# A change to a kernel

A Trainium2 kernel in raw Bass. Each change is traced through the code before it is run; then its result is given, and at the end why.

## The inputs

The reference program's inputs, by name, type and shape:

~~~text
r_white_indices: int32 [2048, 30]
r_black_indices: int32 [2048, 30]
L0_rec_ft_w: float32 [512, 4476]
L0_rec_w1: float32 [512, 1024]
L0_rec_b1: float32 [512]
L0_rec_w2: float32 [256, 512]
L0_rec_b2: float32 [256]
L0_rec_w3: float32 [128, 256]
L0_rec_b3: float32 [128]
L0_rec_wo: float32 [1, 128]
L0_rec_bo: float32 [1]
~~~

## The kernel

This version passes the check below.

~~~python
import concourse.bass as bass
from concourse import mybir
from contextlib import ExitStack
SIDES = 2
ACTIVE = 30
FEATURES = 4476
HIDDEN = 512
BATCH = 2048
TILE = 128
HIGHS = -(-FEATURES // TILE)
PADDED = HIGHS * TILE
CHUNK = 512
PAIRS = BATCH // CHUNK
ROWS = 4
CHAINS = 3
GATHERED = CHAINS * TILE // SIDES
COUNTED = CHUNK - GATHERED
QUADS = COUNTED // ROWS
ALL_QUADS = SIDES * PAIRS * QUADS
INDEX_PART = (ALL_QUADS - QUADS) // 2
PAIRS_OF_INDICES = ROWS * ACTIVE
GROUP = 4
GROUPS = QUADS // GROUP
COUNTS = HIGHS * ROWS
COUNT_STRIDE = 256
UNIT_TILES = HIDDEN // TILE
SECTIONS = 5
SECTION = HIGHS // SECTIONS
SECTION_COLUMNS = SECTION * TILE
RING = 5
H1 = 512
H2 = 256
H3 = 128
MAX_FLOAT_EXPONENT_PAIR = 254
SCALED_EXPONENT = 14
def nnue_kernel(nc, indices, gather_indices, code_table, unit_matrix, ft_w, feature_rows, w1, w2, w3, biases, bo, out):
    F32, F16, I32 = mybir.dt.float32, mybir.dt.float16, mybir.dt.int32
    ALU, ACT, AX = mybir.AluOpType, mybir.ActivationFunctionType, mybir.AxisListType
    ctx = ExitStack()
    with ctx:
        def sb(name, shape, dt):
            return ctx.enter_context(nc.sbuf_tensor(name, shape, dt))
        def pb(name, shape, dt):
            return ctx.enter_context(nc.psum_tensor(name, shape, dt))
        def sem(name):
            return ctx.enter_context(nc.semaphore(name))
        weights = sb("weights", [TILE, 2, HIGHS, HIDDEN], F16)
        multihot_region = sb("multihot_region", [TILE, (HIGHS * COUNTED * (SIDES - 1) + 2 * 2 * PADDED)], F16)
        multihot = [multihot_region[:, HIGHS * COUNTED * i:HIGHS * COUNTED * (i + 1)]
                    .rearrange("p (k n) -> p k n", n=COUNTED) for i in range(SIDES)]
        mlp_region = sb("mlp_region", [TILE, 8 * H1 + 4 * H2 + 2 * H3], F32)
        hidden_region = sb("hidden_region", [TILE, H1 // TILE + SIDES * UNIT_TILES, CHUNK], F32)
        hidden1 = hidden_region[:, 0:H1 // TILE, :]
        hidden0 = hidden_region[:, H1 // TILE:, :]
        small_region = sb("small_region", [TILE, 2 * 2 * SECTION_COLUMNS], F16)
        high_hot = sb("high_hot", [PAIRS_OF_INDICES, RING, COUNTS, GROUP], F16)
        low_hot = sb("low_hot", [PAIRS_OF_INDICES, RING, TILE, GROUP], F16)
        high = sb("high", [PAIRS_OF_INDICES, ALL_QUADS], F16)
        low = sb("low", [PAIRS_OF_INDICES, ALL_QUADS], F16)
        codes = sb("codes", [PAIRS_OF_INDICES, COUNTS + TILE, GROUP], F16)
        high_codes = codes[:, 0:COUNTS, :]
        low_codes = codes[:, COUNTS:COUNTS + TILE, :]
        section_largest = sb("section_largest", [TILE, UNIT_TILES, SECTIONS], F32)
        largest = sb("largest", [TILE, UNIT_TILES], F32)
        power = sb("power", [TILE, UNIT_TILES], I32)
        unscale = sb("unscale", [TILE, UNIT_TILES], F32)
        scale = sb("scale", [TILE, UNIT_TILES], F32)
        bias = sb("bias", [TILE, 8], F32)
        bias_out = sb("bias_out", [1, 1], F32)
        listed = sb("listed", [TILE, PAIRS, CHAINS, ACTIVE], I32)
        equal = sb("equal", [TILE, CHAINS, ACTIVE, ACTIVE - 1], F16)
        repeated = sb("repeated", [TILE, CHAINS, ACTIVE], F16)
        rows_wanted = sb("rows_wanted", [TILE, CHAINS, ACTIVE], I32)
        sums = [sb(f"sums{chain}", [TILE, HIDDEN], F32) for chain in range(CHAINS)]
        unit_matrix32 = sb("unit_matrix32", [TILE, TILE], F32)
        hidden_words = hidden_region[:, :, :].rearrange("p k n -> p (k n)")
        stages = [hidden_words[:, hidden_words.shape[1] - PADDED:]]
        stages += [multihot_region[:, HIGHS * COUNTED + 2 * PADDED * i:HIGHS * COUNTED + 2 * PADDED * (i + 1)]
                   .bitcast(F32) for i in range(2)]
        stages += [mlp_region[:, 0:PADDED]]
        w1_sb = mlp_region[:, 0:8 * H1].rearrange("p (k n) -> p k n", n=H1)
        w2_sb = mlp_region[:, 8 * H1:8 * H1 + 4 * H2].rearrange("p (k n) -> p k n", n=H2)
        w3_sb = mlp_region[:, 8 * H1 + 4 * H2:].rearrange("p (k n) -> p k n", n=H3)
        index = hidden_words[0:PAIRS_OF_INDICES, 0:ALL_QUADS].bitcast(I32)
        high_int = hidden_words[0:PAIRS_OF_INDICES, ALL_QUADS:ALL_QUADS + INDEX_PART].bitcast(I32)
        identity_at = hidden_words.shape[1] - PADDED - TILE // 2
        identity = hidden_words[:, identity_at:identity_at + TILE // 2].bitcast(F16)
        assert ALL_QUADS + INDEX_PART <= identity_at and identity_at + TILE // 2 <= H1 // TILE * CHUNK
        split = small_region[:, :].rearrange("p (s h n) -> p s h n", s=2, h=2)
        hidden2 = small_region[:, 0:2 * 2 * CHUNK].bitcast(F32).rearrange("p (k n) -> p k n", n=CHUNK)
        hidden3 = small_region[:, 4 * CHUNK:6 * CHUNK].bitcast(F32)
        scores = hidden2[0:1, 0, :]
        transform_banks = pb("transform", [TILE, 2, CHUNK], F32)
        transform = transform_banks[:, :, 0:COUNTED]
        counts = pb("counts", [TILE, 2, GROUP, COUNT_STRIDE], F32)
        layer = pb("layer", [TILE, 2, CHUNK], F32)
        turned = [layer[:, i, :].bitcast(F16)[:, 0:SECTION_COLUMNS] for i in range(2)]
        index_loaded = sem("index_loaded")
        codes_loaded = sem("codes_loaded")
        identity_loaded = sem("identity_loaded")
        first_stage_loaded = [sem(f"first_stage{s}_loaded") for s in range(SECTIONS)]
        stage_loaded = [None] + [sem(f"stage{m}_loaded") for m in range(1, UNIT_TILES)]
        mlp_loaded = sem("mlp_loaded")
        bias_loaded = sem("bias_loaded")
        pad_cleared = sem("pad_cleared")
        index_steps = sem("index_steps")
        onehots_ready = sem("onehots_ready")
        counted = sem("counted")
        multihot_ready = sem("multihot_ready")
        maxima_found = sem("maxima_found")
        scale_steps = sem("scale_steps")
        listed_loaded = sem("listed_loaded")
        equal_cleared = sem("equal_cleared")
        repeat_steps = sem("repeat_steps")
        rows_ready = sem("rows_ready")
        gathered = [sem(f"gathered{chain}") for chain in range(CHAINS)]
        sums_turned = sem("sums_turned")
        sums_clipped = sem("sums_clipped")
        high_split = sem("high_split")
        low_split = sem("low_split")
        pool_split = sem("pool_split")
        section_scaled = sem("section_scaled")
        high_turned = sem("high_turned")
        low_turned = sem("low_turned")
        high_placed = sem("high_placed")
        low_placed = sem("low_placed")
        transform_done = sem("transform_done")
        transform_read = sem("transform_read")
        hidden0_ready = sem("hidden0_ready")
        layer_done = sem("layer_done")
        layer_read = sem("layer_read")
        stored = sem("stored")
        LAYER_BANKS = H1 // TILE + H2 // TILE + H3 // TILE + 1
        def wait_low_split(engine, n):
            if n > 0:
                engine.wait_ge(low_split, vector_splits(n))
            if n in POOL_SECTIONS:
                engine.wait_ge(pool_split, POOL_SECTIONS.index(n) + 1)
        block = ctx.enter_context(nc.Block())
        @block.sync
        def _(sp):
            sp.dma_start(index, indices).then_inc(index_loaded, 16)
            for s in range(SECTIONS):
                columns = slice(s * SECTION_COLUMNS, min((s + 1) * SECTION_COLUMNS, FEATURES))
                sp.dma_start(stages[0][:, columns], ft_w[0:TILE, columns]).then_inc(first_stage_loaded[s], 16)
            for m in range(1, UNIT_TILES):
                sp.dma_start(stages[m][:, 0:FEATURES], ft_w[m * TILE:(m + 1) * TILE, :])\
                    .then_inc(stage_loaded[m], 16)
            sp.dma_start(listed[:, :, :, :], gather_indices).then_inc(listed_loaded, 16)
            sp.wait_ge(high_split, UNIT_TILES * SECTIONS)
            wait_low_split(sp, UNIT_TILES * SECTIONS - 1)
            sp.dma_start(w1_sb, w1).then_inc(mlp_loaded, 16)
            sp.dma_start(w2_sb, w2).then_inc(mlp_loaded, 16)
            sp.dma_start(w3_sb, w3).then_inc(mlp_loaded, 16)
            with sp.Fori(0, PAIRS) as pair:
                sp.wait_ge(layer_read, LAYER_BANKS * pair + LAYER_BANKS)
                sp.dma_start(out[0:1, bass.ds(pair * CHUNK, CHUNK)], scores).then_inc(stored, 16)
            sp.wait_ge(stored, 16 * PAIRS)
        @block.gpsimd
        def _(pool):
            for stage in stages:
                nc.gpsimd.memset(stage[:, FEATURES:PADDED], 0.0).then_inc(pad_cleared, 1)
            nc.gpsimd.memset(equal[:, :, :, :], 0.0).then_inc(equal_cleared, 1)
            nc.gpsimd.memset(unit_matrix32[:, :], 0.0).then_inc(equal_cleared, 1)
            pool.wait_ge(equal_cleared, 2)
            nc.gpsimd.affine_select(out=unit_matrix32[:, :], in_=unit_matrix32[:, :], compare_op=ALU.not_equal,
                                    fill=1.0, base=0, pattern=[[-1, TILE]], channel_multiplier=1)\
                .then_inc(equal_cleared, 1)
            for i, n in enumerate(POOL_SECTIONS):
                m, s = divmod(n, SECTIONS)
                section = stages[m][:, s * SECTION_COLUMNS:(s + 1) * SECTION_COLUMNS]
                pool.wait_ge(high_split, n + 1)
                nc.gpsimd.tensor_scalar(section, section, scale[:, m:m + 1], 1.0, ALU.mult, ALU.mult)\
                    .then_inc(section_scaled, 1)
                pool.wait_ge(section_scaled, i + 1)
                if n >= 2:
                    pool.wait_ge(low_turned, n - 1)
                nc.gpsimd.tensor_tensor(split[:, n % 2, 1, :], section, split[:, n % 2, 0, :],
                                        ALU.subtract).then_inc(pool_split, 1)
            with pool.Fori(0, PAIRS) as pair:
                pool.wait_ge(rows_ready, pair + 1)
                for j in range(ACTIVE):
                    for chain in range(CHAINS):
                        if j:
                            pool.wait_ge(gathered[chain], 16 * ACTIVE * pair + 16 * j)
                        pool.nop(nofuse=True)
                        nc.gpsimd.indirect_dma_start(
                            out=sums[chain][:, :], out_offset=None, in_=feature_rows,
                            in_offset=bass.IndirectOffsetOnAxis(ap=rows_wanted[:, chain, j:j + 1], axis=0),
                            compute_op=ALU.add if j else ALU.bypass).then_inc(gathered[chain], 16)
        @block.vector
        def _(dve):
            def split_indices(part, first, size):
                quads = slice(first, first + size)
                to = slice(0, size)
                nc.vector.tensor_scalar(high_int[:, to], index[:, quads], 7, None,
                                        ALU.arith_shift_right).then_inc(index_steps, 1)
                dve.wait_ge(index_steps, 3 * part + 1)
                nc.vector.tensor_copy(high[:, quads], high_int[:, to]).then_inc(index_steps, 1)
                dve.wait_ge(index_steps, 3 * part + 2)
                nc.vector.scalar_tensor_tensor(out=low[:, quads], in0=high[:, quads], scalar=-float(TILE),
                                               in1=index[:, quads], op0=ALU.mult, op1=ALU.add)\
                    .then_inc(index_steps, 1)
                dve.wait_ge(index_steps, 3 * part + 3)
            def compare(group, slot, ring_full=True):
                if ring_full:
                    dve.wait_ge(counted, group - (RING - 1))
                quads = bass.ds(group * GROUP, GROUP)
                nc.vector.tensor_tensor(
                    high_hot[:, slot, :, :], high_codes,
                    high[:, quads].unsqueeze(1).to_broadcast([PAIRS_OF_INDICES, COUNTS, GROUP]), ALU.is_equal)
                nc.vector.tensor_tensor(
                    low_hot[:, slot, :, :], low_codes,
                    low[:, quads].unsqueeze(1).to_broadcast([PAIRS_OF_INDICES, TILE, GROUP]), ALU.is_equal)\
                    .then_inc(onehots_ready, 1)
            def section_maximum(m, s):
                if m == 0:
                    dve.wait_ge(first_stage_loaded[s], 16)
                else:
                    dve.wait_ge(stage_loaded[m], 16)
                dve.wait_ge(pad_cleared, m + 1)
                nc.vector.tensor_reduce(section_largest[:, m, s:s + 1],
                                        stages[m][:, s * SECTION_COLUMNS:(s + 1) * SECTION_COLUMNS], AX.X,
                                        ALU.max, apply_absolute_value=True).then_inc(maxima_found, 1)
            def weight_scale(m):
                dve.wait_ge(maxima_found, SECTIONS * (m + 1))
                column = slice(m, m + 1)
                nc.vector.tensor_reduce(largest[:, column], section_largest[:, m, :], AX.X, ALU.max)\
                    .then_inc(scale_steps, 1)
                dve.wait_ge(scale_steps, 4 * m + 1)
                nc.vector.tensor_scalar(power[:, column], largest[:, column].bitcast(I32), 0xFF << 23, None,
                                        ALU.bitwise_and).then_inc(scale_steps, 1)
                dve.wait_ge(scale_steps, 4 * m + 2)
                nc.vector.tensor_scalar(unscale[:, column].bitcast(I32), power[:, column],
                                        float((SCALED_EXPONENT + 1) << 23), float(SCALED_EXPONENT << 23),
                                        ALU.max, ALU.subtract).then_inc(scale_steps, 1)
                dve.wait_ge(scale_steps, 4 * m + 3)
                nc.vector.tensor_scalar(scale[:, column].bitcast(I32), unscale[:, column].bitcast(I32),
                                        -1.0, float(MAX_FLOAT_EXPONENT_PAIR << 23),
                                        ALU.mult, ALU.add).then_inc(scale_steps, 1)
                dve.wait_ge(scale_steps, 4 * m + 4)
            def split_low(n):
                m, s = divmod(n, SECTIONS)
                if n in POOL_SECTIONS:
                    return
                dve.wait_ge(high_split, n + 1)
                if n >= 2:
                    dve.wait_ge(low_turned, n - 1)
                nc.vector.scalar_tensor_tensor(
                    out=split[:, n % 2, 1, :], in0=stages[m][:, s * SECTION_COLUMNS:(s + 1) * SECTION_COLUMNS],
                    scalar=scale[:, m:m + 1], in1=split[:, n % 2, 0, :],
                    op0=ALU.mult, op1=ALU.subtract).then_inc(low_split, 1)
            def place_low(n):
                m, s = divmod(n, SECTIONS)
                dve.wait_ge(low_turned, n + 1)
                nc.vector.tensor_copy(weights[:, 1, s * SECTION:(s + 1) * SECTION, m * TILE:(m + 1) * TILE],
                                      turned[1].rearrange("p (k n) -> p k n", n=TILE))\
                    .then_inc(low_placed, 1)
            def find_rows(pair):
                for d in range(1, ACTIVE):
                    last = nc.vector.tensor_tensor(
                        equal[:, :, d:ACTIVE, d - 1], listed[:, bass.ds(pair, 1), :, d:ACTIVE].squeeze(1),
                        listed[:, bass.ds(pair, 1), :, 0:ACTIVE - d].squeeze(1), ALU.is_equal)
                last.then_inc(repeat_steps, 1)
                dve.wait_ge(repeat_steps, 2 * pair + 1)
                nc.vector.tensor_reduce(repeated[:, :, :], equal[:, :, :, :], AX.X, ALU.max)\
                    .then_inc(repeat_steps, 1)
                dve.wait_ge(repeat_steps, 2 * pair + 2)
                nc.vector.scalar_tensor_tensor(
                    out=rows_wanted[:, :, :], in0=repeated[:, :, :], scalar=float(FEATURES),
                    in1=listed[:, bass.ds(pair, 1), :, :].squeeze(1), op0=ALU.mult, op1=ALU.max)\
                    .then_inc(rows_ready, 1)
            def clip_sums(pair):
                for chain in range(CHAINS):
                    dve.wait_ge(sums_turned, CHAINS * pair + chain + 1)
                    if chain < SIDES:
                        to = hidden0[:, UNIT_TILES * chain:UNIT_TILES * (chain + 1), COUNTED:COUNTED + TILE]
                        units = layer[:, chain, :].rearrange("p (m n) -> p m n", n=TILE)
                    else:
                        to = hidden0[:, :, COUNTED + TILE:CHUNK].rearrange("p (s m) n -> p s m n", s=SIDES)
                        units = transform_banks[:, 0, :].rearrange("p (m s n) -> p s m n", s=SIDES, m=UNIT_TILES)
                    nc.vector.tensor_scalar(to, units, 1.0, -1.0, ALU.min, ALU.max).then_inc(sums_clipped, 1)
            def clip(unit_tile, bank, row, m):
                dve.wait_ge(transform_done, unit_tile + 1)
                nc.vector.tensor_scalar(hidden0[:, row, 0:COUNTED], transform[:, bank, :],
                                        unscale[:, bass.ds(m, 1)], 1.0, ALU.mult, ALU.min)\
                    .then_inc(transform_read, 1)
                dve.wait_ge(transform_read, unit_tile + 1)
                nc.vector.tensor_scalar(hidden0[:, row, 0:COUNTED], hidden0[:, row, 0:COUNTED], -1.0, None, ALU.max)\
                    .then_inc(hidden0_ready, 1)
            dve.wait_ge(index_loaded, 16)
            split_indices(0, 0, QUADS)
            dve.wait_ge(codes_loaded, 16)
            for g in range(EARLY_GROUPS):
                compare(g, g % RING, g >= RING)
                for section in EARLY_MAXIMA.get(g, ()):
                    section_maximum(0, section)
            weight_scale(0)
            for g in extra_groups():
                compare(g, g % RING)
            split_low(0)
            for s in range(SECTIONS):
                if s + 1 < SECTIONS:
                    split_low(s + 1)
                for g in second_groups(s):
                    compare(g, g % RING)
                if s > 0:
                    place_low(s - 1)
            for s in range(SECTIONS):
                for g in third_groups(s):
                    compare(g, g % RING)
                section_maximum(1, s)
                if s == LAST_PLACED_AT:
                    place_low(SECTIONS - 1)
            weight_scale(1)
            split_low(SECTIONS)
            dve.wait_ge(listed_loaded, 16)
            dve.wait_ge(equal_cleared, 1)
            for g in first_chunk_groups(0):
                compare(GROUPS + g, g % RING)
            for n in range(UNIT_TILES * SECTIONS):
                m, s = divmod(n, SECTIONS)
                if n == ROWS_AT:
                    find_rows(0)
                for section in LATER_MAXIMA.get(n, ()):
                    section_maximum(*section)
                    if section[1] == SECTIONS - 1:
                        weight_scale(section[0])
                for t in turned_after(n):
                    if t + 1 < UNIT_TILES * SECTIONS:
                        split_low(t + 1)
                if n + 1 < UNIT_TILES * SECTIONS:
                    for g in first_chunk_groups(n + 1):
                        compare(GROUPS + g, g % RING)
                for t in turned_after(n):
                    place_low(t)
                if n == SECTIONS - 1:
                    split_indices(1, QUADS, INDEX_PART)
                    split_indices(2, QUADS + INDEX_PART, INDEX_PART)
                if s == SECTIONS - 1:
                    clip(m, m % 2, m, m)
            def products_of(chunk, side):
                with dve.Fori(0, UNIT_TILES // 2) as half:
                    for parity in range(2):
                        m = 2 * half + parity
                        for j in range(TILE_GROUPS * parity, TILE_GROUPS * (parity + 1)):
                            compare(GROUPS * chunk + GROUPS + 2 * TILE_GROUPS * half + j, j % RING)
                        clip(UNIT_TILES * chunk + m, parity, UNIT_TILES * side + m, m)
            with dve.Fori(0, PAIRS - 1) as pair:
                products_of(2 * pair + 1, 1)
                clip_sums(pair)
                find_rows(pair + 1)
                products_of(2 * pair + 2, 0)
            for m in range(UNIT_TILES):
                clip(UNIT_TILES * (2 * PAIRS - 1) + m, m % 2, UNIT_TILES + m, m)
            clip_sums(PAIRS - 1)
        @block.scalar
        def _(act):
            act.dma_start(codes[:, :, :], code_table).then_inc(codes_loaded, 16)
            act.dma_start(identity, unit_matrix).then_inc(identity_loaded, 16)
            act.dma_start(bias[:, :], biases).then_inc(bias_loaded, 16)
            act.dma_start(bias_out[:, :], bo).then_inc(bias_loaded, 16)
            def place_multihot(group, bank, quad_columns, side):
                act.wait_ge(counted, group + 1)
                nc.scalar.activation(
                    multihot[side][:, :, quad_columns].rearrange("p h (q b) -> p h q b", b=ROWS),
                    counts[:, bank, :, 0:COUNTS].rearrange("p q (h b) -> p h q b", b=ROWS),
                    ACT.Sign).then_inc(multihot_ready, 1)
            def split_high(n):
                m, s = divmod(n, SECTIONS)
                if s == 0:
                    act.wait_ge(scale_steps, 4 * m + 4)
                if n >= 2:
                    wait_low_split(act, n - 2)
                    act.wait_ge(high_turned, n - 1)
                columns = slice(s * SECTION_COLUMNS, (s + 1) * SECTION_COLUMNS)
                nc.scalar.activation(split[:, n % 2, 0, :], stages[m][:, columns], ACT.Copy,
                                     scale=scale[:, m:m + 1]).then_inc(high_split, 1)
            def place_high(n):
                m, s = divmod(n, SECTIONS)
                act.wait_ge(high_turned, n + 1)
                nc.scalar.activation(weights[:, 0, s * SECTION:(s + 1) * SECTION, m * TILE:(m + 1) * TILE],
                                     turned[0].rearrange("p (k n) -> p k n", n=TILE), ACT.Copy)\
                    .then_inc(high_placed, 1)
            def columns_of(g):
                return slice(g * GROUP * ROWS, (g + 1) * GROUP * ROWS)
            def columns_at(g):
                return bass.ds(g * (GROUP * ROWS), GROUP * ROWS)
            for g in range(EARLY_GROUPS):
                place_multihot(g, g % 2, columns_of(g), 0)
            split_high(0)
            split_high(1)
            for s in range(SECTIONS):
                place_high(s)
                if s + 2 < SECTIONS:
                    split_high(s + 2)
                for g in second_groups(s):
                    place_multihot(g, g % 2, columns_of(g), 0)
            for s in range(SECTIONS):
                for g in third_groups(s):
                    place_multihot(g, g % 2, columns_of(g), 0)
            split_high(SECTIONS)
            split_high(SECTIONS + 1)
            for n in range(UNIT_TILES * SECTIONS):
                groups = first_chunk_groups(n)
                if groups and groups[0] == 0:
                    wait_low_split(act, 3 * SECTIONS - 1)
                for g in groups:
                    place_multihot(GROUPS + g, g % 2, columns_of(g), 1)
                for t in turned_after(n):
                    place_high(t)
                    if t + 2 < UNIT_TILES * SECTIONS:
                        split_high(t + 2)
            def place_groups(first_group, side):
                with act.Fori(0, UNIT_TILES // 2) as half:
                    for j in range(2 * TILE_GROUPS):
                        g = 2 * TILE_GROUPS * half + j
                        place_multihot(first_group + g, j % 2, columns_at(g), side)
            def relu_bank(pair, bank_number, to):
                act.wait_ge(layer_done, LAYER_BANKS * pair + bank_number + 1)
                nc.scalar.activation(to, layer[:, bank_number % 2, :], ACT.Relu,
                                     bias=bias[:, bank_number:bank_number + 1]).then_inc(layer_read, 1)
            def relu_layers(pair):
                for t in range(H1 // TILE):
                    relu_bank(pair, t, hidden1[:, t, :])
                for t in range(H2 // TILE):
                    relu_bank(pair, 4 + t, hidden2[:, t, :])
                relu_bank(pair, 6, hidden3)
            def score(pair):
                act.wait_ge(layer_done, LAYER_BANKS * pair + LAYER_BANKS)
                nc.scalar.activation(scores, layer[0:1, 1, :], ACT.Identity, bias=bias_out[:, :])\
                    .then_inc(layer_read, 1)
            act.wait_ge(bias_loaded, 32)
            with act.Fori(0, PAIRS - 1) as pair:
                place_groups(GROUPS * (2 * pair + 2), 0)
                relu_layers(pair)
                place_groups(GROUPS * (2 * pair + 3), 1)
                score(pair)
                act.wait_ge(stored, 16 * pair + 16)
            relu_layers(PAIRS - 1)
            score(PAIRS - 1)
        @block.tensor
        def _(pe):
            def count(group, slot, bank, first=False):
                pe.wait_ge(onehots_ready, group + 1)
                if not first:
                    pe.wait_ge(multihot_ready, group - 1)
                for q in range(GROUP):
                    last = nc.tensor.matmul(counts[:, bank, q, 0:COUNTS], low_hot[:, slot, :, q],
                                            high_hot[:, slot, :, q], start=True, stop=True)
                last.then_inc(counted, 1)
            def turn(n):
                for part, was_placed, was_turned in ((0, high_placed, high_turned), (1, low_placed, low_turned)):
                    if part == 0:
                        pe.wait_ge(high_split, n + 1)
                    else:
                        wait_low_split(pe, n)
                    if n:
                        pe.wait_ge(was_placed, n)
                    for k in range(SECTION):
                        last = nc.tensor.transpose(turned[part][:, k * TILE:(k + 1) * TILE],
                                                   split[:, n % 2, part, k * TILE:(k + 1) * TILE],
                                                   identity)
                    last.then_inc(was_turned, 1)
            def multiply(side, units, bank, s, positions=slice(0, COUNTED), between=()):
                between = list(between)
                for k in range(s * SECTION, (s + 1) * SECTION):
                    for part in range(2):
                        last = nc.tensor.matmul(transform[:, bank, positions], weights[:, part, k, units],
                                                multihot[side][:, k, positions],
                                                start=(k == 0 and part == 0),
                                                stop=(k == HIGHS - 1 and part == 1))
                    if between and (k - s * SECTION) % 2 == 1:
                        count(*between.pop(0))
                for group in between:
                    count(*group)
                return last
            for g in range(EARLY_GROUPS):
                count(g, g % RING, g % 2, first=g < 2)
            pe.wait_ge(identity_loaded, 16)
            first_half = slice(0, COUNTED // 2)
            second_half = slice(COUNTED // 2, COUNTED)
            def multiply_first_half(s):
                if s == 0:
                    pe.wait_ge(multihot_ready, GROUPS // 2)
                pe.wait_ge(high_placed, s + 1)
                pe.wait_ge(low_placed, s + 1)
                multiply(0, slice(0, TILE), 0, s, first_half, [(g, g % RING, g % 2) for g in third_groups(s)])
            for s in range(SECTIONS):
                turn(s)
                for g in second_groups(s):
                    count(g, g % RING, g % 2)
                if s >= SECTIONS - HALF_FROM:
                    multiply_first_half(s - (SECTIONS - HALF_FROM))
            for s in range(HALF_FROM, SECTIONS):
                multiply_first_half(s)
            pe.wait_ge(multihot_ready, GROUPS)
            for n in range(UNIT_TILES * SECTIONS):
                m, s = divmod(n, SECTIONS)
                if m >= 2 and s == 0:
                    pe.wait_ge(transform_read, m - 1)
                if m > 0:
                    pe.wait_ge(high_placed, n + 1)
                    pe.wait_ge(low_placed, n + 1)
                last = multiply(0, slice(m * TILE, (m + 1) * TILE), m % 2, s,
                                slice(0, COUNTED) if m > 0 else second_half,
                                [(GROUPS + g, g % RING, g % 2) for g in first_chunk_groups(n)])
                if s == SECTIONS - 1:
                    last.then_inc(transform_done, 1)
                for t in turned_after(n):
                    turn(t)
            def multiply_chunk(chunk, side):
                with pe.Fori(0, UNIT_TILES // 2) as half:
                    pe.wait_ge(multihot_ready, GROUPS * chunk + GROUPS)
                    for parity in range(2):
                        m = 2 * half + parity
                        pe.wait_ge(transform_read, UNIT_TILES * chunk + m - 1)
                        counts_made = 0
                        for s in range(SECTIONS):
                            last = multiply(side, bass.ds(m * TILE, TILE), parity, s)
                            if s == SECTIONS - 1:
                                last.then_inc(transform_done, 1)
                            while counts_made < TILE_GROUPS * (s + 1) // SECTIONS:
                                j = TILE_GROUPS * parity + counts_made
                                count(GROUPS * chunk + GROUPS + 2 * TILE_GROUPS * half + j, j % RING, j % 2)
                                counts_made += 1
            def dense(pair, bank_number, weight, activation, inputs_ready, before):
                tiles = len(weight)
                pe.wait_ge(inputs_ready, before)
                for k in range(tiles):
                    if k == tiles - 1:
                        pe.wait_ge(inputs_ready, before + 1)
                    last = nc.tensor.matmul(layer[:, bank_number % 2, :], weight[k], activation[:, k, :],
                                            start=(k == 0), stop=(k == tiles - 1))
                last.then_inc(layer_done, 1)
            def turn_sums(pair):
                for chain in range(CHAINS):
                    pe.wait_ge(gathered[chain], 16 * ACTIVE * pair + 16 * ACTIVE)
                    if chain == 2:
                        pe.wait_ge(transform_read, SIDES * UNIT_TILES * (pair + 1) - 1)
                    bank = layer[:, chain, :] if chain < 2 else transform_banks[:, 0, :]
                    for m in range(UNIT_TILES):
                        last = nc.tensor.transpose(bank[:, m * TILE:(m + 1) * TILE],
                                                   sums[chain][:, m * TILE:(m + 1) * TILE], unit_matrix32[:, :])
                    last.then_inc(sums_turned, 1)
            def later_layers(pair):
                banks = LAYER_BANKS * pair
                pe.wait_ge(sums_clipped, CHAINS * pair + CHAINS)
                for t in range(H1 // TILE):
                    if t >= 2:
                        pe.wait_ge(layer_read, banks + t - 1)
                    dense(pair, t, [w1_sb[:, k, t * TILE:(t + 1) * TILE] for k in range(SIDES * UNIT_TILES)],
                          hidden0, hidden0_ready, SIDES * UNIT_TILES * pair + 7)
                for t in range(H2 // TILE):
                    if t == 1:
                        pe.wait_ge(layer_read, banks + 4)
                    dense(pair, 4 + t, [w2_sb[:, k, t * TILE:(t + 1) * TILE] for k in range(H1 // TILE)],
                          hidden1, layer_read, banks + 3)
                dense(pair, 6, [w3_sb[:, k, :] for k in range(H2 // TILE)], hidden2, layer_read, banks + 5)
            def output_layer(pair):
                pe.wait_ge(layer_read, LAYER_BANKS * pair + 7)
                nc.tensor.matmul(layer[0:1, 1, :], bias[:, 7:8], hidden3, start=True, stop=True)\
                    .then_inc(layer_done, 1)
            pe.wait_ge(mlp_loaded, 48)
            pe.wait_ge(equal_cleared, 3)
            pe.wait_ge(bias_loaded, 32)
            with pe.Fori(0, PAIRS - 1) as pair:
                multiply_chunk(2 * pair + 1, 1)
                turn_sums(pair)
                later_layers(pair)
                multiply_chunk(2 * pair + 2, 0)
                output_layer(pair)
            pe.wait_ge(layer_read, LAYER_BANKS * (PAIRS - 1))
            pe.wait_ge(multihot_ready, GROUPS * SIDES * PAIRS)
            for m in range(UNIT_TILES):
                pe.wait_ge(transform_read, UNIT_TILES * (SIDES * PAIRS - 1) + m - 1)
                for s in range(SECTIONS):
                    last = multiply(1, slice(m * TILE, (m + 1) * TILE), m % 2, s)
                last.then_inc(transform_done, 1)
            turn_sums(PAIRS - 1)
            later_layers(PAIRS - 1)
            output_layer(PAIRS - 1)
TILE_GROUPS = GROUPS // UNIT_TILES
assert 2 * TILE_GROUPS % RING == 0
EARLY_GROUPS = 8
LATE_GROUPS = EARLY_GROUPS + 2 * SECTIONS
POOL_SECTIONS = (0, 2, 4)
def vector_splits(n):
    return n + 1 - sum(p <= n for p in POOL_SECTIONS)
EARLY_MAXIMA = {3: (0, 1), 4: (2,), 5: (3, 4)}
LATER_MAXIMA = {n: ((2 + n // SECTIONS, n % SECTIONS),) for n in range(2 * SECTIONS)}
ROWS_AT = 0
LAST_PLACED_AT = 3
def extra_groups():
    return ()
def second_groups(s):
    return range(EARLY_GROUPS + 2 * s, EARLY_GROUPS + 2 * s + 2)
def third_groups(s):
    if s < HALF_FROM:
        return range(0)
    rest, steps, s = GROUPS - LATE_GROUPS, SECTIONS - HALF_FROM, s - HALF_FROM
    return range(LATE_GROUPS + rest * s // steps, LATE_GROUPS + rest * (s + 1) // steps)
HALF_FROM = 3
def turned_after(n):
    def through(n):
        return max(SECTIONS, min(UNIT_TILES * SECTIONS, n + 3 + (n >= 7) + (n >= 9)))
    return range(through(n - 1), through(n))
def first_chunk_groups(n):
    first, last = 11, UNIT_TILES * SECTIONS
    if n < first:
        return range(0)
    return range(GROUPS * (n - first) // (last - first), GROUPS * (n - first + 1) // (last - first))
def kernel(**inputs):
    import numpy as np
    import concourse.bacc as bacc
    from concourse.bass_utils import run_bass_kernel_spmd
    def counted(name):
        a = np.asarray(inputs[name]).reshape(PAIRS, CHUNK, ACTIVE)[:, :COUNTED]
        a = a.reshape(PAIRS, QUADS, ROWS, ACTIVE)
        return a.transpose(2, 3, 0, 1).reshape(PAIRS_OF_INDICES, PAIRS, QUADS)
    def gathered(name):
        return np.asarray(inputs[name]).reshape(PAIRS, CHUNK, ACTIVE)[:, COUNTED:].transpose(1, 0, 2)
    white, black = gathered("r_white_indices"), gathered("r_black_indices")
    chains = [white[:TILE], black[:TILE], np.concatenate([white[TILE:], black[TILE:]])]
    def both(side):
        return np.ascontiguousarray(np.stack([side("r_white_indices"), side("r_black_indices")], axis=2))
    def tiled(name):
        a = np.asarray(inputs["L0_rec_" + name]).T
        return np.ascontiguousarray(a.reshape(-1, TILE, a.shape[1]).transpose(1, 0, 2))
    def columns(name):
        return np.asarray(inputs["L0_rec_" + name]).reshape(-1, TILE).T
    owner = np.arange(PAIRS_OF_INDICES)[:, None, None] // ACTIVE
    high_codes = np.where(np.arange(ROWS)[None, None, :] == owner, np.arange(HIGHS)[None, :, None], -1)
    low_codes = np.broadcast_to(np.arange(TILE), (PAIRS_OF_INDICES, TILE))
    codes = np.concatenate([high_codes.reshape(PAIRS_OF_INDICES, COUNTS), low_codes], axis=1)
    arrays = {
        "indices": both(counted).reshape(PAIRS_OF_INDICES, ALL_QUADS),
        "gather_indices": np.ascontiguousarray(np.stack(chains, axis=2)),
        "codes": np.repeat(codes[:, :, None], GROUP, axis=2).astype(np.float16),
        "identity": np.eye(TILE, dtype=np.float16),
        "ft_w": np.ascontiguousarray(inputs["L0_rec_ft_w"]),
        "feature_rows": np.pad(np.asarray(inputs["L0_rec_ft_w"]).T, ((0, 1), (0, 0))),
        "w1": tiled("w1"), "w2": tiled("w2"), "w3": tiled("w3"),
        "biases": np.ascontiguousarray(np.concatenate(
            [columns("b1"), columns("b2"), columns("b3"), columns("wo")], axis=1)),
        "bo": np.asarray(inputs["L0_rec_bo"]).reshape(1, 1),
    }
    nc = bacc.Bacc("TRN2", target_bir_lowering=False, num_devices=1)
    args = {name: nc.dram_tensor(f"{name}_dram", a.shape, mybir.dt.from_np(a.dtype), kind="ExternalInput").ap()
            for name, a in arrays.items()}
    out = nc.dram_tensor("scores_dram", (1, BATCH), mybir.dt.float32, kind="ExternalOutput").ap()
    nnue_kernel(nc, *args.values(), out)
    result = run_bass_kernel_spmd(nc, [{f"{name}_dram": a for name, a in arrays.items()}], core_ids=[0])
    return result.results[0]["scores_dram"].reshape(BATCH)
~~~

## The check

Each version is built for the chip and then run in the instruction-level simulator with its race detector on. The run must end, and the outputs must be finite and agree with the reference within bounds. A version can fail by a data race, a semaphore race, a deadlock, NaN or inf, wrong values, a read of memory that it has not written, or a refusal by the build. The simulator fills memory that was never written with NaN and refuses most reads of bytes that still belong to an earlier tile.

## Change 1, to the kernel above

~~~diff
--- before.py
+++ after.py
@@ -584,7 +584,7 @@
 assert 2 * TILE_GROUPS % RING == 0
 EARLY_GROUPS = 8
 LATE_GROUPS = EARLY_GROUPS + 2 * SECTIONS
-POOL_SECTIONS = (0, 2, 4)
+POOL_SECTIONS = (2, 4)
 def vector_splits(n):
     return n + 1 - sum(p <= n for p in POOL_SECTIONS)
 EARLY_MAXIMA = {3: (0, 1), 4: (2,), 5: (3, 4)}
~~~

### Trace

1. The diff has one hunk. `POOL_SECTIONS` goes from `(0, 2, 4)` to `(2, 4)`. It touches the gpsimd section loop (`section_scaled`, `pool_split`), the vector engine's `split_low` (`low_split`), `vector_splits`, and every `wait_low_split` on sync, scalar and tensor. The buffers are `split[:, n % 2, 1, :]` in `small_region` and stage 0.

2. Pool loop: `i, n` now runs (0, 2), (1, 4). For n=2: `pool.wait_ge(high_split, 3)`, scale in place, `section_scaled` 1, `pool_split` 1 after `low_turned >= 1`. For n=4: `high_split >= 5`, `section_scaled >= 2`, `low_turned >= 3`, `pool_split` 2. `POOL_SECTIONS.index(n) + 1` gives 1 for n=2 and 2 for n=4, which matches. The pool side closes.

3. Does the vector engine really produce section 0? `split_low(0)` no longer returns early. It waits `high_split >= 1`, skips the `low_turned` wait because n < 2, reads `stages[0]` columns 0 to 895, `scale[:, 0:1]` and `split[:, 0, 0, :]`, writes `split[:, 0, 1, :]`, and increments `low_split` to 1. `weight_scale(0)` ends with `dve.wait_ge(scale_steps, 4)`, so `scale` is ready. The operands are those of every other vector section, all in SBUF and starting at partition 0. The producer is sound.

4. Counts: `vector_splits(0)` = 1, (1) = 2, (2) = 3 - 1 = 2, (3) = 3, (4) = 5 - 2 = 3, (5) = 4, (14) = 13, (19) = 18. The vector engine increments for 0, 1, 3, 5, ..., 19, which is 18 in all. Sync's wait for n=19 asks for 18 and is met. The numbers agree for every n that reaches the wait.

5. Which n reaches it? The helper reads `if n > 0:` followed by `engine.wait_ge(low_split, vector_splits(n))`, then `if n in POOL_SECTIONS:`. For n=0 the first condition is false, and now the second is false too. Thus `wait_low_split(engine, 0)` emits nothing, whereas before it emitted `pool_split >= 1`.

6. Consumer on tensor: `turn(0)`. Part 0 waits `high_split >= 1`. Part 1 calls `wait_low_split(pe, 0)`, which is empty, and `if n:` skips `was_placed`. The seven transposes of `split[:, 0, 1, k * TILE:(k + 1) * TILE]` then issue. Could another wait imply the vector write? Before `turn(0)` the tensor queue waits on `onehots_ready` up to 8, `multihot_ready` up to 6 and `identity_loaded`. The eighth `onehots_ready` comes from `compare(7)`, ahead of `split_low(0)` in the vector queue. `high_split` 1 comes from scalar before the vector write can start. None of these follows the write, so the write and the read of `split[:, 0, 1, :]` are unordered.

7. Overlap in time: both start from `high_split` reaching 1. The vector instruction covers 896 elements; the Trainium skill's 1x vector rate of about one element per cycle at 0.96 GHz puts that near 1 µs. The seven part 0 transposes take well under that when streaming 128 columns each. The part 1 reads therefore probably fall before or during the write. Bytes not yet written there would be NaN fill, since `small_region` has no earlier writer in this slot.

8. Second consumer: `split_high(2)` calls `wait_low_split(act, 0)`, also empty, then `act.wait_ge(high_turned, 1)`. It overwrites `split[:, 0, 0, :]`, which the vector's `split_low(0)` reads as `in1`. `high_turned` 1 comes from part 0 of `turn(0)`, which does not wait for the vector. `place_high(0)` precedes it on scalar but waits only on the same semaphore. This is a second unordered pair, a write after read.

9. Later reuse of slot 0 part 1: pool at n=2 waits `low_turned >= 1`, from the tensor's part 1 read, not the vector's write. The vector's `split_low(0)` is not in that chain, so a write/write pair on `split[:, 0, 1, :]` also lacks an order except through `high_split >= 3`, which step 8 shows is itself independent of the vector. For n=1, `low_split >= 2` covers the vector queue properly.

10. Deadlock: no wait lost its increment, since `low_split` reaches 18 and `pool_split` 2. The run can proceed. Semaphore increments keep one source each, so no semaphore race arises.

11. Weighing: the missing `low_split >= 1` wait leaves the tensor read of section 0's low half unordered with the vector write on every schedule. NaN reaching `turned[1]` is a possible consequence if the read comes first. With the race detector on, the unordered access to `split[:, 0, 1, :]` is forecast as the first failure.

Verdict before the run: it fails with a data race (chance of passing: 3 in 100).

### Result

The version failed with a data race.

~~~text
RaceCondition: Single-core race (core 0)
READ(small_region) without proper synchronization with prior op WRITE(small_region) which is DVE instruction #29, but this READ is only synchronized with DVE instructions through #28.
Prior Instruction I-678 : DVE TensorScalarPtr wait:S[high_split]>=1 out=[dt.float16@small_region_set+896:[[3584, 128], [1, 896]]] in=[dt.float32@hidden_region_set+1664:[[6144, 128], [1, 896]], dt.float32@scale_set:[[4, 128], [1, 1]], dt.float16@small_region_set:[[3584, 128], [1, 896]]] op0=AluOpType.mult reverse0=False op1=AluOpType.subtract reverse1=False apply_transpose=False is_tensor_scalar_addr=False is_scalar_tensor_tensor=True is_tensor_tensor_scan=False negate_second_output=False  update:S[low_split]++1
Current Instruction I-2304 :  PE Matmult out=[dt.float16@layer_set+1024:[[2048, 128], [1, 128]]] in=[dt.float16@hidden_region_set+3200:[[12288, 128], [1, 128]], dt.float16@small_region_set+896:[[3584, 128], [1, 128]]] start_tensor_calc=True stop_tensor_calc=True is_transpose=True tile_size=(128, 128) tile_position=(0, 0) 
~~~

## Trying a fix

Steps 5 and 6 found it: I-678, DVE #29, is `split_low(0)` writing `small_region` at offset 896, and I-2304 is the first part 1 transpose of `turn(0)`. The guard `if n > 0:` must follow `vector_splits(n)`; that also orders step 8's `split_high(2)`.

~~~diff
--- before.py
+++ after.py
@@ -133,5 +133,5 @@
         LAYER_BANKS = H1 // TILE + H2 // TILE + H3 // TILE + 1
         def wait_low_split(engine, n):
-            if n > 0:
+            if vector_splits(n) > 0:
                 engine.wait_ge(low_split, vector_splits(n))
             if n in POOL_SECTIONS:
~~~

For n=0 the helper now emits `low_split >= 1`, so `turn(0)` part 1 and `split_high(2)` follow the vector instruction; the pool write for n=2 follows through `low_turned >= 1`. Every other n keeps its wait. `split_low(0)` needs only `high_split >= 1`, which scalar gives before `place_high(0)`, so no cycle appears. The total of 18 still meets sync's last wait. A hidden second fault is the small remaining risk. Chance of passing: 95 in 100.

The patched version passed the check.

The passing run confirms the race is gone; the pairs of steps 8 and 9 raised nothing either. It was not run on a chip. The patch cures the fault, adding only the two missing waits (in `turn(0)` and before `split_high(2)`), and keeps section 0 on the vector engine. "must follow `vector_splits(n)`" is too strong: `vector_splits(0)` is 1 here, so dropping `if n > 0:` would also serve. No other printed place needs mending.

## Why change 1 failed

The rule is that a read on another engine must be ordered after the write, by a wait on an increment that follows the write, directly or through other waits. Before the change, `if n > 0:` was harmless, since section 0 belonged to GpSimd and the helper emitted `pool_split >= 1`.

A chip is exposed too: the Trainium skill's architecture page says the engines run unsynchronized except through semaphores, so stale low halves can enter `weights` (not run).

The trace in hindsight. Steps 5 and 6 decided it, and both hold: the helper emits nothing for n=0, and no other Tensor wait follows the vector write. The counts hold as well: `low_split` reaches 18, `vector_splits(19)` is 18 and `pool_split` reaches 2. The timing in step 7 is an estimate that the finding does not need.

The pairs in step 8 (`split_high(2)` overwriting `split[:, 0, 0, :]`) and step 9 (GpSimd at n=2 overwriting `split[:, 0, 1, :]`) follow from the code, though the failing run named neither. In the patched version `wait_low_split(act, 0)` and `wait_low_split(pe, 0)` both become `low_split >= 1`. The first orders step 8's pair directly; the second orders step 9's pair through `low_turned >= 1`.

To carry over. When a change moves work to another engine by editing a tuple that a wait helper consults, evaluate the helper for each moved index, the first one above all, and check that it still emits a wait on the new producer's semaphore, or that another wait already orders the consumer after the new producer's write.
